# A change to a kernel

A Trainium2 kernel in raw Bass. Each change is traced through the code before it is run; then its result is given, and at the end why.

## The kernel

This version passes the check below. Parts that the changes do not touch are left out, as marked.

~~~python
import concourse.bass as bass
from concourse import mybir
from contextlib import ExitStack
def gnn_stack_kernel(
    nc, x, src, dst, edge_attr, W0, root, gamma, beta, W_l, W_r, att, bias1,
    gW0, gb0, gW1, gb1, gW2, gb2, W3, b3, out,
):
    fp32 = mybir.dt.float32
    bf16 = mybir.dt.bfloat16
    i32 = mybir.dt.int32
    ALU = mybir.AluOpType
    ACT = mybir.ActivationFunctionType
    AX = mybir.AxisListType.X
    P = 128
    N, F = x.shape
    E = src.shape[0]
    D = edge_attr.shape[1]
    KS = W0.shape[0]
    T = (N + P - 1) // P
    TF = N // P
    NR = N - TF * P
    J = 4
    S = 8
    SD = 4
    GE = J * P
    NG = -(-E // (GE * S)) * S
    IT = NG // S
    NB = -(-NG * J // P)
    CH = NB * P
# ... lines 30 to 35 left out
    BIG = 1.0e30
# ... lines 37 to 41 left out
    dst_rows = nc.dram_tensor("dst_rows", (CH * P,), fp32).ap()
    bounds_dram = nc.dram_tensor("bounds_dram", (NB * P // J * 2,), i32).ap()
    ctx = ExitStack()
    with ctx:
        def sb(name, shape, dt=fp32):
            return ctx.enter_context(nc.sbuf_tensor(name, shape, dt))
        def pb(name, cols):
            return ctx.enter_context(nc.psum_tensor(name, [P, cols], fp32))
        def sem(name):
            return ctx.enter_context(nc.semaphore(name))
        X = sb("X", [P, T * F])
        H = sb("H", [P, T * F])
        A = sb("A", [P, T * F])
        R = sb("R", [P, T * F])
        Q = sb("Q", [P, T * 3 * F], bf16)
        Xv, Hv, Av, Rv = (a[:, :].rearrange("p (t f) -> p t f", f=F) for a in (X, H, A, R))
        Qv = Q[:, :].rearrange("p (t s f) -> p t s f", s=3, f=F)
        srci = sb("srci", [P, CH], i32)
        dstf = sb("dstf", [P, CH])
        idx_ring = sb("idx_ring", [P, S * J], i32)
        gath = sb("gath", [P, S * J * P])
        bounds = sb("bounds", [1, NB * P // J * 2], i32)
        gath_spline = gath[:, :].rearrange("p (s j c) -> p s j c", s=S, j=J)[:, :, :, 0:F]
        gath_gat = gath[:, :].rearrange("p (s j c) -> p s j c", s=S, j=J)
        gath_sum = gath[:, :].bitcast(bf16).rearrange("p (s j c) -> p s j c", s=S, j=J)[:, :, :, 0:3 * F]
        ident = sb("ident", [P, P])
        ones = sb("ones", [P, P])
        iota_row = sb("iota_row", [P, P])
        tile_base = sb("tile_base", [P, T])
        node_no = sb("node_no", [P, T])
# ... lines 72 to 74 left out
        w_spline = sb("w_spline", [P, KS // 2 * F])
# ... lines 76 to 82 left out
        att_mat = sb("att_mat", [P, P])
        stage = sb("stage", [P, TG * P])
        hT = sb("hT", [P, TG * P])
        cnt = sb("cnt", [P, T])
        rdeg = sb("rdeg", [P, T])
        dinv = sb("dinv", [P, T])
        mx = sb("mx", [P, T])
        den = sb("den", [P, T])
# ... lines 91 to 97 stand in the diff
        raw_dst = A[:, 0:NB * P].bitcast(i32).rearrange("p (b e) -> p b e", b=NB)
        raw_src = A[:, NB * P:2 * NB * P].bitcast(i32).rearrange("p (b e) -> p b e", b=NB)
        rawf_dst = A[:, 2 * NB * P:3 * NB * P].rearrange("p (b e) -> p b e", b=NB)
        raw_att = R[:, 0:NB * P * D].rearrange("p (b e) -> p b e", b=NB)
# ... lines 102 to 123 stand in the diff
        raw_clear = sem("raw_clear")
        pool_const = sem("pool_const")
        pool_step = sem("pool_step")
        rows_float = sem("rows_float")
        rows_stored = sem("rows_stored")
# ... lines 129 to 132 left out
        bounds_loaded = sem("bounds_loaded")
        link_sem = sem("link_sem")
        node_act = sem("node_act")
        node_vec = sem("node_vec")
        layer_in = sem("layer_in")
# ... lines 138 to 145 stand in the diff
        bn_sum = sem("bn_sum")
        table_rows = sem("table_rows")
        table_ready = sem("table_ready")
        staged = sem("staged")
        prod_t = sem("prod_t")
# ... lines 151 to 154 left out
        idx_ready = [sem(f"idx_ready{s}") for s in range(S)]
        gathered = [sem(f"gathered{s}") for s in range(S)]
        slot_free = [sem(f"slot_free{s}") for s in range(S)]
        bc_ready = [sem(f"bc_ready{s}") for s in range(SD)]
        bc_free = [sem(f"bc_free{s}") for s in range(SD)]
# ... lines 160 to 181 stand in the diff
        block = ctx.enter_context(nc.Block())
        SPLINE, GAT, GCN, SAGE = 0, 1, 2, 5
        G_ROOT, G_GAT, G_GCN, G_SAGE = 0, NT, 2 * NT, 5 * NT
        def vec(k, cols=F):
            return vecs[:, k * F:k * F + cols]
        def over_tiles(ap):
            return ap.unsqueeze(1).to_broadcast([P, T, F])
        def over_features(ap):
            return ap.unsqueeze(2).to_broadcast([P, T, F])
        def wait_apart(eng, register, semaphore, target):
            eng.reg_mov(register, target)
            eng.wait_ge(loaded_edges, 16 * 9)
            eng.wait_ge(semaphore, register)
        def group_bounds(eng, i, regs):
            eng.load(regs, bounds[0:1, bass.ds(i * 2 * S, 2 * S)])
        def tiles(eng, regs, s):
# ... lines 198 to 203 stand in the diff
            for raw, lst in ((raw_dst, dst), (raw_src, src)):
                full = EB * P * P
                sp.dma_start(raw[:, 0:EB, :], lst[0:full].rearrange("(b r e) -> r b e", b=EB, r=P)).then_inc(loaded_edges, 16)
                sp.dma_start(raw[0:ER, EB, :], lst[full:full + ER * P].rearrange("(r e) -> r e", e=P)).then_inc(loaded_edges, 16)
                sp.dma_start(raw[ER:ER + 1, EB, 0:EL], lst[full + ER * P:E].rearrange("(r e) -> r e", r=1)).then_inc(loaded_edges, 16)
            ea = edge_attr.rearrange("e d -> (e d)")
            full = EB * P * P * D
            sp.dma_start(raw_att[:, 0:EB, :], ea[0:full].rearrange("(b r e) -> r b e", b=EB, r=P)).then_inc(loaded_edges, 16)
            sp.dma_start(raw_att[0:ER, EB, :], ea[full:full + ER * P * D].rearrange("(r e) -> r e", r=ER)).then_inc(loaded_edges, 16)
            sp.dma_start(raw_att[ER:ER + 1, EB, 0:EL * D], ea[full + ER * P * D:E * D].rearrange("(r e) -> r e", r=1)).then_inc(loaded_edges, 16)
            sp.dma_start(Xv[:, 0:TF, :], x[0:TF * P, :].rearrange("(t p) f -> p t f", p=P)).then_inc(loaded_nodes, 16)
            sp.dma_start(Xv[0:NR, TF, :], x[TF * P:N, :]).then_inc(loaded_nodes, 16)
            sp.wait_ge(rows_float, 1)
            sp.dma_start(dst_rows.rearrange("(b r e) -> r b e", b=NB, r=P), rawf_dst).then_inc(rows_stored, 16)
            sp.wait_ge(bounds_ready, 1)
# ... lines 219 to 228 stand in the diff
                            sp.wait_ge(bc_free[s % SD], i * (S // SD) + (s // SD + 1))
                            row = dst_rows[bass.ds(i * (S * GE) + s * GE, GE)]
                            sp.dma_start(dst_bc[:, s % SD, :],
# ... lines 232 to 253 stand in the diff
            sp.wait_ge(stored, 32)
        @block.gpsimd
        def _(pool):
            nc.gpsimd.memset(ident[:, :], 0.0).then_inc(pool_step, 1)
            nc.gpsimd.memset(ones[:, :], 1.0).then_inc(pool_step, 1)
            nc.gpsimd.iota(iota_row[:, :], [[1, P]], base=0, channel_multiplier=0,
                           allow_small_or_imprecise_dtypes=True).then_inc(pool_step, 1)
            nc.gpsimd.iota(tile_base[:, :], [[P, T]], base=0, channel_multiplier=0,
                           allow_small_or_imprecise_dtypes=True).then_inc(pool_step, 1)
            nc.gpsimd.iota(node_no[:, :], [[P, T]], base=0, channel_multiplier=1,
                           allow_small_or_imprecise_dtypes=True).then_inc(pool_step, 1)
            pool.wait_ge(pool_step, 5)
            nc.gpsimd.affine_select(out=ident[:, :], in_=ident[:, :], compare_op=ALU.not_equal, fill=1.0,
                                    base=0, pattern=[[-1, P]], channel_multiplier=1).then_inc(pool_const, 1)
            pool_count = pool.alloc_register("pool_count")
            def edge_pass(table, dest, done, tables_stored):
                wait_apart(pool, pool_count, table_ready, tables_stored)
                with pool.Fori(0, IT) as i:
                    for s in range(S):
                        wait_apart(pool, pool_count, idx_ready[s], (i + done + 1) * 16)
                        for j in range(J):
                            nc.gpsimd.indirect_dma_start(
                                out=dest[:, s, j, :], out_offset=None, in_=table,
                                in_offset=bass.IndirectOffsetOnAxis(ap=idx_ring[:, s * J + j:s * J + j + 1], axis=0),
                            ).then_inc(gathered[s], 16)
# ... lines 279 to 284 left out
        def _(act):
# ... lines 286 to 307 left out
            def stage_tiles(parts, first):
                K = sum(p.shape[2] for p in parts)
                to = stage[:, 0:TG * K].rearrange("p (t k) -> p t k", k=K)
                with act.Fori(0, NT) as i:
                    act.wait_ge(prod_t, i + (first + 1))
                    at = 0
                    for part in parts:
                        k = part.shape[2]
                        nc.scalar.activation(to[:, :, at:at + k], part[:, bass.ds(i * TG, TG), :], ACT.Copy).then_inc(staged, 1)
                        at += k
            regs = [act.alloc_register(f"act_bound{k}") for k in range(2 * S)]
            visit = act.alloc_register("act_visit")
# ... lines 320 to 332 stand in the diff
            node_step(bn[:, 3 * F:4 * F], bn[:, 3 * F:4 * F], ACT.Sqrt)
            node_step(H[:, :], H[:, :], ACT.Exp)
            layernorm_steps()
# ... lines 336 to 355 stand in the diff
                stage_tiles([Hv], layer * NT + G_GCN)
                act.wait_ge(split_ask, layer * 2 + 1)
                nc.scalar.activation(Qv[:, :, 0, :], Rv, ACT.Copy).then_inc(split_done, 1)
                act.wait_ge(split_ask, layer * 2 + 2)
                nc.scalar.activation(Qv[:, :, 1, :], Hv, ACT.Copy).then_inc(split_done, 1)
            layernorm_steps()
            node_step(Hv, Qv[:, :, 0, :], ACT.Copy)
            node_step(Rv, Qv[:, :, 1, :], ACT.Copy)
            act.wait_ge(layer_in, 6)
            stage_tiles([Av, Hv], G_SAGE)
        @block.tensor
        def _(pe):
# ... lines 368 to 372 left out
            for n, (rows, k) in enumerate(jobs):
                if n >= 2:
                    pe.wait_ge(set_e, n - 1)
                nc.tensor.transpose(psA[:, (n % 2) * 512:(n % 2) * 512 + P], rows, ident[:, :]).then_inc(set_t, 1)
            nc.tensor.transpose(psB[0:NB, 0:P], cmm[:, 0:NB], ident[:, :]).then_inc(set_t, 1)
            nc.tensor.transpose(psB[0:NB, 512:512 + P], cmm[:, NB:2 * NB], ident[:, :]).then_inc(set_t, 1)
            pe.wait_ge(loaded_params, 16 * 18)
            nc.tensor.transpose(psC[:, 0:F], w3_raw[:, :], ident[0:F, 0:F]).then_inc(set_t, 1)
            pe_count = pe.alloc_register("pe_count")
            def product(K, w, NW, first, parts=1, staged_before=None):
                with pe.Fori(0, NT) as i:
                    wait_apart(pe, pe_count, staged, i * parts + (staged_before + parts))
                    for k in range(TG):
                        ins = nc.tensor.transpose(psA[0:K, k * P:(k + 1) * P], stage[:, k * K:(k + 1) * K], ident[:, :])
                    ins.then_inc(prod_t, 1)
                    pe.wait_ge(prod_te, i + (first + 1))
                    for k in range(TG):
                        ins = nc.tensor.matmul(psB[:, k * NW:(k + 1) * NW], hT[0:K, k * P:(k + 1) * P], w, start=True, stop=True)
                    ins.then_inc(prod_m, 1)
            regs = [pe.alloc_register(f"pe_bound{k}") for k in range(2 * S)]
# ... lines 393 to 446 stand in the diff
                    group_bounds(pe, i, regs)
                    for s in range(S):
                        pe.wait_ge(gathered[s], (i + done + 1) * (16 * J))
                        with tiles(pe, regs, s):
                            pe.reg_add(visit, visit, 1)
                            pe.wait_ge(oh16_ready, visit)
                            for j in range(J):
                                for part in range(3):
                                    ins = nc.tensor.matmul(psD[:, 0:F], oh16v[:, j, :], gath_sum[:, s, j, part * F:(part + 1) * F],
                                                           start=(j == 0 and part == 0), stop=(j == J - 1 and part == 2))
                            ins.then_inc(sum16_ready, 1)
            with pe.Fori(0, 3) as layer:
                wait_apart(pe, pe_count, w_ready, layer + 1)
                with pe.Fori(0, NT) as i:
                    wait_apart(pe, pe_count, staged, layer * NT + i + (2 * NT + 1))
                    for k in range(TG):
                        ins = nc.tensor.transpose(psA[0:F, k * P:(k + 1) * P], stage[:, k * F:(k + 1) * F], ident[:, :])
                    ins.then_inc(prod_t, 1)
                    pe.wait_ge(prod_te, layer * NT + i + (G_GCN + 1))
                    for k in range(TG):
                        ins = nc.tensor.matmul(psB[:, k * F:(k + 1) * F], hT[0:F, k * P:(k + 1) * P], w_cur[:, :], start=True, stop=True)
                    ins.then_inc(prod_m, 1)
# ... lines 469 to 472 left out
        def _(dve):
            chain = [0]
            def link(ins):
                chain[0] += 1
                ins.then_inc(link_sem, 1)
                dve.wait_ge(link_sem, chain[0])
# ... lines 479 to 483 left out
            dve.wait_ge(loaded_edges, 16 * 9)
# ... lines 485 to 490 left out
            for n in range((2 + D) * NB):
# ... lines 492 to 495 left out
                if n < NB:
                    V.tensor_copy(dstf[:, at], ps).then_inc(set_e, 1)
# ... lines 498 to 503 left out
            link(V.tensor_scalar(hat[:, :, :, 0], hat[:, :, :, 1], -1.0, 1.0, ALU.mult, ALU.add))
# ... lines 505 to 507 left out
            V.tensor_reduce(bf[:, :, 0], psB[0:NB, 0:P].rearrange("b (g j) -> b g j", j=J), AX, ALU.min)
            link(V.tensor_reduce(bf[:, :, 1], psB[0:NB, 512:512 + P].rearrange("b (g j) -> b g j", j=J), AX, ALU.max))
            link(V.tensor_scalar(bf[:, :, 0], bf[:, :, 0], float(T * P - 1), None, ALU.min))
            link(V.tensor_tensor(bf[:, :, 1], bf[:, :, 1], bf[:, :, 0], ALU.max))
            link(V.tensor_copy(bnd_i[:, :], bnd_f[:, :]))
            link(V.tensor_scalar(bnd_i[:, :], bnd_i[:, :], 7, None, ALU.arith_shift_right))
# ... lines 514 to 519 stand in the diff
            link(V.memset(cnt[:, :], 0.0))
            for semaphore in slot_free + bc_free + [prod_t]:
                V.engine_nop().then_inc(semaphore, 1)
            asked = [0]
            def ask_act(ins):
                asked[0] += 1
                ins.then_inc(node_vec, 1)
                dve.wait_ge(node_act, asked[0])
            def layernorm_relu():
                link(V.tensor_reduce(s1[:, :], Xv, AX, ALU.add))
                link(V.tensor_scalar(s1[:, :], s1[:, :], 1.0 / F, None, ALU.mult))
                ask_act(V.tensor_tensor(Rv, Xv, over_features(s1[:, :]), ALU.subtract))
                link(V.tensor_reduce(s2[:, :], Hv, AX, ALU.add))
                ask_act(V.tensor_scalar(s2[:, :], s2[:, :], 1.0 / F, EPS, ALU.mult, ALU.add))
                link(V.reciprocal(s2[:, :], s2[:, :]))
                return V.scalar_tensor_tensor(Hv, Rv, 0.0, over_features(s2[:, :]), ALU.max, ALU.mult)
            regs = [dve.alloc_register(f"dve_bound{k}") for k in range(2 * S)]
            visit = dve.alloc_register("dve_visit")
            dve.reg_mov(visit, 0)
            def free_slot(s):
                V.engine_nop().then_inc(slot_free[s], 1)
            dve.wait_ge(loaded_nodes, 32)
            layernorm_relu().then_inc(table_rows, 1)
# ... lines 543 to 548 stand in the diff
                    col = i * (S * J) + s * J
                    h3 = hat[:, bass.ds(col, J), :, :]
                    V.tensor_tensor(hat2, h3[:, :, 1, :].unsqueeze(3).to_broadcast([P, J, 2, 2]),
                                    h3[:, :, 0, :].unsqueeze(2).to_broadcast([P, J, 2, 2]), ALU.mult).then_inc(hat2_ready, 1)
                    dve.wait_ge(hat2_ready, i * S + (s + 1))
                    V.tensor_tensor(hat8, h3[:, :, 2, :].unsqueeze(3).to_broadcast([P, J, 2, 4]),
                                    hat2.rearrange("p j a b -> p j (a b)").unsqueeze(2).to_broadcast([P, J, 2, 4]),
# ... lines 556 to 574 stand in the diff
                    V.tensor_copy(hT[0:K, :], psA[0:K, 0:TG * P]).then_inc(prod_te, 1)
                    dve.wait_ge(prod_m, i + first + 1)
                    evac(i)
            link(V.engine_nop())
            link(V.tensor_scalar(s1[:, :], cnt[:, :], 1.0, None, ALU.max))
            V.reciprocal(rdeg[:, :], s1[:, :])
            ask_act(V.tensor_scalar(s2[:, :], cnt[:, :], 1.0, None, ALU.add))
            V.reciprocal(dinv[:, :], s2[:, :])
            link(V.engine_nop())
            link(V.tensor_tensor(Av, Av, over_features(rdeg[:, :]), ALU.mult))
            def root_out(i):
                at = Av[:, bass.ds(i * TG, TG), :]
                V.tensor_tensor(at, at, psB[:, 0:TG * F].rearrange("p (t f) -> p t f", f=F), ALU.add)
            product_steps(G_ROOT, F, root_out)
            link(V.engine_nop())
            V.tensor_reduce(bn[:, 0:F], Av.rearrange("p t f -> p f t"), AX, ALU.add).then_inc(bn_ask, 1)
# ... lines 591 to 595 left out
            V.tensor_reduce(bn[:, F:2 * F], Hv.rearrange("p t f -> p f t"), AX, ALU.add).then_inc(bn_ask, 1)
# ... lines 597 to 604 left out
            link(V.scalar_tensor_tensor(A[:, :], A[:, :], 0.0, H[:, :], ALU.max, ALU.add))
            link(V.scalar_tensor_tensor(X[:, :], A[:, :], -1.0, X[:, :], ALU.add, ALU.add))
            layernorm_relu().then_inc(layer_in, 1)
            def gat_out(i):
                ps = psB[:, 0:TG * 2 * F].rearrange("p (t a f) -> p t a f", a=2, f=F)
                V.tensor_copy(Av[:, bass.ds(i * TG, TG), :], ps[:, :, 0, :])
                V.tensor_copy(Rv[:, bass.ds(i * TG, TG), :], ps[:, :, 1, :])
            product_steps(G_GAT, F, gat_out)
            V.engine_nop().then_inc(table_rows, 1)
            link(V.engine_nop())
            link(V.tensor_tensor(H[:, :], A[:, :], R[:, :], ALU.add))
            link(V.scalar_tensor_tensor(H[:, :], H[:, :], SLOPE, H[:, :], ALU.mult, ALU.max))
            link(V.tensor_tensor(Hv, Hv, over_tiles(vec(ATT)), ALU.mult))
# ... lines 618 to 651 stand in the diff
            link(V.tensor_tensor(X[:, :], X[:, :], A[:, :], ALU.add))
            link(V.tensor_tensor(Xv, Xv, over_tiles(vec(B1)), ALU.add))
            layernorm_relu().then_inc(layer_in, 1)
            dve.reg_mov(visit, 0)
            def sum_pass():
                with dve.Fori(0, IT) as i:
                    group_bounds(dve, i, regs)
                    for s in range(S):
                        col = i * (S * J) + s * J
                        with tiles(dve, regs, s) as t:
                            dve.reg_add(visit, visit, 1)
                            V.scalar_tensor_tensor(oh16v, iota_row[:, :].unsqueeze(1).to_broadcast([P, J, P]),
                                                   tile_base[:, bass.ds(t, 1)],
                                                   dstf[:, bass.ds(col, J)].unsqueeze(2).to_broadcast([P, J, P]),
                                                   ALU.add, ALU.is_equal).then_inc(oh16_ready, 1)
                            dve.wait_ge(sum16_ready, visit)
# ... lines 668 to 670 left out
            with dve.Fori(0, 3) as layer:
                count = [0]
                def layer_link(ins):
                    count[0] += 1
                    ins.then_inc(layer_sem, 1)
                    dve.wait_ge(layer_sem, layer * LINKS + count[0])
                V.tensor_copy(w_cur[:, :], w_gcn[:, bass.ds(layer * F, F)]).then_inc(w_ready, 1)
# ... lines 678 to 682 left out
                V.engine_nop().then_inc(split_ask, 1)
                dve.wait_ge(split_done, layer * 2 + 1)
                V.tensor_tensor(Hv, Rv, Qv[:, :, 0, :], ALU.subtract).then_inc(split_ask, 1)
                dve.wait_ge(split_done, layer * 2 + 2)
# ... lines 687 to 699 left out
            V.tensor_tensor(Qv[:, :, 2, :], Rv, Qv[:, :, 1, :], ALU.subtract).then_inc(table_rows, 1)
# ... lines 701 to 704 left out
            V.tensor_tensor(Av, Av, over_features(rdeg[:, :]), ALU.mult).then_inc(layer_in, 1)
# ... lines 706 to 709 left out
            V.engine_nop().then_inc(out_ready, 1)
# ... lines 711 to 728 left out
~~~

## The check

Each version is built for the chip and then run in the instruction-level simulator with its race detector on. The run must end, and the outputs must be finite and agree with the reference within bounds. A version can fail by a data race, a semaphore race, a deadlock, NaN or inf, wrong values, a read of memory that it has not written, or a refusal by the build. The simulator fills memory that was never written with NaN and refuses most reads of bytes that still belong to an earlier tile.

## Change 1, to the kernel above

~~~diff
--- before.py
+++ after.py
@@ -91,7 +91,6 @@
         s1 = sb("s1", [P, T])
         s2 = sb("s2", [P, T])
         bn = sb("bn", [P, 4 * F])
-        small = sb("small", [P, 8])
         cmm = sb("cmm", [P, 2 * NB])
         bnd_f = sb("bnd_f", [NB, 2 * P // J])
         bnd_i = sb("bnd_i", [NB, 2 * P // J], i32)
@@ -102,22 +101,37 @@
         rawf_src = H[:, 0:NB * P].rearrange("p (b e) -> p b e", b=NB)
         wmin = H[:, NB * P:2 * NB * P].rearrange("p (b e) -> p b e", b=NB)
         hat = Q[:, 0:NG * J * D * 4].bitcast(fp32).rearrange("p (c d w) -> p c d w", d=D, w=2)
-        z = R[:, 0:J * KS * F].rearrange("p (j k f) -> p j k f", j=J, k=KS)
-        o = J * KS * F
+        z = R[:, 0:2 * J * KS * F].rearrange("p (w j c) -> p w j c", w=2, j=J)
+        o = 2 * J * KS * F
         oh32 = R[:, o:o + GE].rearrange("p (j n) -> p j n", j=J)
-        zt = R[:, o + GE:o + 2 * GE]
-        hat2 = R[:, o + 2 * GE:o + 2 * GE + 4 * J].rearrange("p (j a b) -> p j a b", a=2, b=2)
-        hat8 = R[:, o + 2 * GE + 4 * J:o + 2 * GE + 12 * J].rearrange("p (j a b) -> p j a b", a=2, b=4)
+        zs = R[:, o + GE:o + 2 * GE]
+        zt = R[:, o + 2 * GE:o + 3 * GE]
+        o += 3 * GE
+        hat2 = R[:, o:o + 4 * J].rearrange("p (j a b) -> p j a b", a=2, b=2)
+        hat8 = R[:, o + 4 * J:o + 12 * J].rearrange("p (j a b) -> p j a b", a=2, b=4)
         Q32 = Q[:, :].bitcast(fp32)
         dst_bc = Q32[:, 0:SD * GE].rearrange("p (s e) -> p s e", s=SD)
-        oT, neg, sT, em, pr, prT = (Q32[:, (SD + k) * GE:(SD + k + 1) * GE] for k in range(6))
-        xr_t = Q32[:, (SD + 6) * GE:(SD + 6) * GE + P].rearrange("p (a f) -> p a f", a=2)
+        o = SD * GE
+        oT = Q32[:, o:o + 4 * GE]
+        neg = Q32[:, o + 4 * GE:o + 5 * GE]
+        sT = Q32[:, o + 5 * GE:o + 7 * GE]
+        o += 7 * GE
+        em, pr, prT = (Q32[:, o + k * GE:o + (k + 1) * GE] for k in range(3))
+        xr_t = Q32[:, o + 3 * GE:o + 3 * GE + P].rearrange("p (a f) -> p a f", a=2)
+        floor = sb("floor", [P, 1])
+        neg_max = sb("neg_max", [P, 1])
+        diff = sb("diff", [P, 1])
+        gmax = sb("gmax", [P, 1])
+        edge_count = sb("edge_count", [P, 4])
+        decay = sb("decay", [P, 4])
+        row_sum = sb("row_sum", [P, 4])
         oh16 = sb("oh16", [P, GE], bf16)
         oh16v = oh16[:, :].rearrange("p (j n) -> p j n", j=J)
         psA = pb("psA", 1024)
         psB = pb("psB", 1024)
-        psC = pb("psC", 512)
-        psD = pb("psD", 512)
+        psCD = pb("psCD", 1024)
+        psC, psD = psCD[:, 0:512], psCD[:, 512:1024]
+        psE = pb("psE", 1024)
         loaded_edges = sem("loaded_edges")
         loaded_nodes = sem("loaded_nodes")
         loaded_params = sem("loaded_params")
@@ -138,8 +152,6 @@
         layer_sem = sem("layer_sem")
         split_ask = sem("split_ask")
         split_done = sem("split_done")
-        mask_ready = sem("mask_ready")
-        att_sum = sem("att_sum")
         oh16_ready = sem("oh16_ready")
         sum16_ready = sem("sum16_ready")
         bn_ask = sem("bn_ask")
@@ -160,22 +172,29 @@
         hat2_ready = sem("hat2_ready")
         hat8_ready = sem("hat8_ready")
         z_ready = sem("z_ready")
+        oh_ready = [sem(f"oh_ready{j}") for j in range(J)]
+        oh_used = [sem(f"oh_used{j}") for j in range(J)]
+        zs_ready = sem("zs_ready")
+        zsT_ready = sem("zsT_ready")
         zt_ready = sem("zt_ready")
-        zt_moved = sem("zt_moved")
-        oh_ready = sem("oh_ready")
-        sum_ready = sem("sum_ready")
+        spline_sum = sem("spline_sum")
+        spline_added = sem("spline_added")
+        mask_ready = sem("mask_ready")
         xr_ready = sem("xr_ready")
         s_ready = sem("s_ready")
-        relu_ready = sem("relu_ready")
-        copy_ready = sem("copy_ready")
+        sT_ready = sem("sT_ready")
         e_ready = sem("e_ready")
+        neg_ready = sem("neg_ready")
         gmax_ready = sem("gmax_ready")
         new_max = sem("new_max")
         diff_ready = sem("diff_ready")
-        scale_ready = sem("scale_ready")
+        max_kept = sem("max_kept")
         p_ready = sem("p_ready")
         pT_ready = sem("pT_ready")
         pT_moved = sem("pT_moved")
+        att_sum = sem("att_sum")
+        att_added = sem("att_added")
+        visits_init = sem("visits_init")
         layer_done = sem("layer_done")
         out_ready = sem("out_ready")
         stored = sem("stored")
@@ -198,6 +217,21 @@
             lo = eng.snap(regs[2 * s], min_val=0, max_val=T - 1)
             hi = eng.snap(regs[2 * s + 1], min_val=1, max_val=T)
             return eng.Fori(lo, hi)
+        def registers(eng, name, n):
+            regs = [eng.alloc_register(f"{name}{k}") for k in range(n)]
+            for r in regs:
+                eng.reg_mov(r, 0)
+            return regs
+        def shift(eng, regs, value):
+            for k in range(len(regs) - 1, 0, -1):
+                eng.reg_mov(regs[k], regs[k - 1])
+            eng.reg_mov(regs[0], value)
+        def turn(eng, reg, step, size):
+            eng.reg_alu(reg, reg, step, ALU.add)
+            eng.reg_alu(reg, reg, size - 1, ALU.bitwise_and)
+        def ring(eng, reg, width, size):
+            return bass.ds(eng.snap(reg, min_val=0, max_val=size - width), width)
+        LAG = 4
         @block.sync
         def _(sp):
             sp.wait_ge(raw_clear, 1)
@@ -219,10 +253,10 @@
             sp.dma_start(bounds_dram.rearrange("(b g) -> b g", b=NB), bnd_i[:, :]).then_inc(bounds_stored, 16)
             sp.wait_ge(bounds_stored, 16)
             sp.dma_start(bounds[:, :], bounds_dram.rearrange("(a g) -> a g", a=1)).then_inc(bounds_loaded, 16)
-            def edge_pass(done, with_dst=False):
+            def edge_pass(done, early, with_dst=False):
                 with sp.Fori(0, IT) as i:
                     for s in range(S):
-                        sp.wait_ge(slot_free[s], i + (done + 1))
+                        sp.wait_ge(slot_free[s], i + (done + 1 + (early if s >= LAG else 0)))
                         sp.dma_start(idx_ring[:, s * J:(s + 1) * J],
                                      srci[:, bass.ds(i * (S * J) + s * J, J)]).then_inc(idx_ready[s], 16)
                         if with_dst:
@@ -232,22 +266,22 @@
                                          row.rearrange("(a e) -> a e", a=1).to_broadcast([P, GE])).then_inc(bc_ready[s % SD], 16)
             sp.wait_ge(table_rows, 1)
             sp.dma_start(spline_tab.rearrange("(t p) f -> p t f", p=P), Hv).then_inc(table_ready, 16)
-            edge_pass(SPLINE * IT)
+            edge_pass(SPLINE * IT, 1)
             sp.wait_ge(table_rows, 2)
             rows = gat_tab.rearrange("(t p) (a f) -> p t a f", p=P, a=2)
             for a in range(2):
                 sp.dma_start(rows[:, :, a, :], Av).then_inc(table_ready, 16)
             sp.wait_ge(rows_stored, 16)
-            edge_pass(GAT * IT, with_dst=True)
+            edge_pass(GAT * IT, 2, with_dst=True)
             split_rows = sum_tab.rearrange("(t p) c -> p t c", p=P)
             Qrows = Q[:, :].rearrange("p (t c) -> p t c", t=T)
             with sp.Fori(0, 3) as layer:
                 sp.wait_ge(table_rows, layer + 3)
                 sp.dma_start(split_rows, Qrows).then_inc(table_ready, 16)
-                edge_pass(layer * IT + GCN * IT)
+                edge_pass(layer * IT + GCN * IT, 2)
             sp.wait_ge(table_rows, 6)
             sp.dma_start(split_rows, Qrows).then_inc(table_ready, 16)
-            edge_pass(SAGE * IT)
+            edge_pass(SAGE * IT, 2)
             sp.wait_ge(out_ready, 1)
             sp.dma_start(out[0:TF * P, :].rearrange("(t p) f -> p t f", p=P), Xv[:, 0:TF, :]).then_inc(stored, 16)
             sp.dma_start(out[TF * P:N, :], Xv[0:NR, TF, :]).then_inc(stored, 16)
@@ -320,13 +354,27 @@
             act.reg_mov(visit, 0)
             layernorm_steps()
             act.wait_ge(bounds_loaded, 16)
+            psum_at = act.alloc_register("act_psum_at")
+            act.reg_mov(psum_at, 0)
+            col = act.alloc_register("act_col")
+            act.reg_mov(col, 0)
+            def spline_visit():
+                act.reg_add(visit, visit, 1)
+                old = ring(act, psum_at, GE, 2 * GE)
+                act.wait_ge(oh_used[J - 1], visit)
+                nc.scalar.activation(edge_count[:, ring(act, col, 1, 4)], psE[:, ring(act, psum_at, 1, GE + 1)], ACT.Copy)
+                nc.scalar.activation(zs, psA[:, old], ACT.Copy).then_inc(zs_ready, 1)
+                act.wait_ge(zsT_ready, visit)
+                nc.scalar.activation(zt, psB[:, 0:GE], ACT.Copy).then_inc(zt_ready, 1)
+                turn(act, psum_at, GE, 2 * GE)
+                turn(act, col, 1, 4)
             with act.Fori(0, IT) as i:
                 group_bounds(act, i, regs)
                 for s in range(S):
                     with tiles(act, regs, s):
-                        act.reg_add(visit, visit, 1)
-                        act.wait_ge(zt_ready, visit)
-                        nc.scalar.activation(zt, psA[:, 0:GE], ACT.Copy).then_inc(zt_moved, 1)
+                        spline_visit()
+            with act.Fori(0, 2):
+                spline_visit()
             node_step(s2[:, :], s2[:, :], ACT.Sqrt)
             stage_tiles([Hv], G_ROOT)
             node_step(A[:, :], H[:, :], ACT.Square)
@@ -336,20 +384,30 @@
             act.wait_ge(layer_in, 1)
             stage_tiles([Hv], G_GAT)
             act.reg_mov(visit, 0)
+            old_at = act.alloc_register("act_old_at")
+            act.reg_mov(old_at, 0)
+            act.reg_mov(col, 3)
+            def gat_visit(t):
+                act.reg_add(visit, visit, 1)
+                act.wait_ge(mask_ready, visit)
+                act.wait_ge(s_ready, visit)
+                nc.scalar.activation(xr_t, Rv[:, bass.ds(t, 1), :].to_broadcast([P, 2, F]), ACT.Copy).then_inc(xr_ready, 1)
+                act.wait_ge(pT_ready, visit)
+                nc.scalar.activation(prT, psC[:, 0:GE], ACT.Copy).then_inc(pT_moved, 1)
+                act.wait_ge(diff_ready, visit)
+                c = ring(act, col, 1, 4)
+                nc.scalar.activation(decay[:, c], diff[:, :], ACT.Exp)
+                nc.scalar.activation(pr, em, ACT.Exp, bias=neg_max[:, :], accum_out=row_sum[:, c]).then_inc(p_ready, 1)
+                nc.scalar.activation(neg, oT[:, ring(act, old_at, GE, 4 * GE)], ACT.Copy, bias=-BIG, scale=BIG).then_inc(neg_ready, 1)
+                turn(act, old_at, GE, 4 * GE)
+                turn(act, col, 1, 4)
             with act.Fori(0, IT) as i:
                 group_bounds(act, i, regs)
                 for s in range(S):
                     with tiles(act, regs, s) as t:
-                        act.reg_add(visit, visit, 1)
-                        act.wait_ge(mask_ready, visit)
-                        nc.scalar.activation(xr_t, Rv[:, bass.ds(t, 1), :].to_broadcast([P, 2, F]), ACT.Copy).then_inc(xr_ready, 1)
-                        act.wait_ge(s_ready, visit)
-                        nc.scalar.activation(sT[0:F, :], psA[0:F, 0:GE], ACT.Relu).then_inc(relu_ready, 1)
-                        act.wait_ge(diff_ready, visit)
-                        nc.scalar.activation(small[:, 3:4], small[:, 2:3], ACT.Exp).then_inc(scale_ready, 1)
-                        nc.scalar.activation(pr, em, ACT.Exp, bias=small[:, 1:2], accum_out=small[:, 4:5]).then_inc(p_ready, 1)
-                        act.wait_ge(pT_ready, visit)
-                        nc.scalar.activation(prT, psC[:, 0:GE], ACT.Copy).then_inc(pT_moved, 1)
+                        gat_visit(t)
+            with act.Fori(0, LAG) as t:
+                gat_visit(t)
             layernorm_steps()
             with act.Fori(0, 3) as layer:
                 act.wait_ge(layer_in, layer + 2)
@@ -393,54 +451,95 @@
             visit = pe.alloc_register("pe_visit")
             pe.reg_mov(visit, 0)
             pe.wait_ge(bounds_loaded, 16)
+            psum_at, sum_at = (pe.alloc_register(f"pe_{n}") for n in ("psum_at", "sum_at"))
+            pe.reg_mov(psum_at, GE)
+            pe.reg_mov(sum_at, 0)
+            def spline_visit(w):
+                pe.reg_add(visit, visit, 1)
+                new = ring(pe, psum_at, GE, 2 * GE)
+                count = ring(pe, psum_at, 1, GE + 1)
+                done = ring(pe, sum_at, F, GE + F)
+                for j in range(J):
+                    pe.wait_ge(oh_ready[j], visit)
+                    nc.tensor.matmul(psA[:, new], oh32[:, j, :], z[:, w, j, :], start=(j == 0), stop=(j == J - 1))
+                    nc.tensor.matmul(psE[:, count], oh32[:, j, :], ones[:, 0:1], start=(j == 0),
+                                     stop=(j == J - 1)).then_inc(oh_used[j], 1)
+                    if j == 0:
+                        pe.wait_ge(zs_ready, visit)
+                        for k in range(KS // 2):
+                            ins = nc.tensor.transpose(psB[:, k * P:(k + 1) * P], zs[:, k * P:(k + 1) * P], ident[:, :])
+                        ins.then_inc(zsT_ready, 1)
+                    if j == 1:
+                        pe.wait_ge(zt_ready, visit)
+                        for k in range(KS // 2):
+                            ins = nc.tensor.matmul(psCD[:, done], zt[:, k * P:(k + 1) * P], w_spline[:, k * F:(k + 1) * F],
+                                                   start=(k == 0), stop=(k == KS // 2 - 1))
+                        ins.then_inc(spline_sum, 1)
+                turn(pe, psum_at, GE, 2 * GE)
+                turn(pe, sum_at, GE, 2 * GE)
+            pe.wait_ge(visits_init, 1)
             with pe.Fori(0, IT) as i:
                 group_bounds(pe, i, regs)
                 for s in range(S):
                     pe.wait_ge(z_ready, i * S + (s + 1))
                     with tiles(pe, regs, s):
-                        pe.reg_add(visit, visit, 1)
-                        pe.wait_ge(oh_ready, visit)
-                        for k in range(KS // 2):
-                            for j in range(J):
-                                ins = nc.tensor.matmul(psA[:, k * P:(k + 1) * P], z[:, j, 2 * k:2 * k + 2, :].rearrange("p a f -> p (a f)"),
-                                                       oh32[:, j, :], start=(j == 0), stop=(j == J - 1))
-                        ins.then_inc(zt_ready, 1)
-                        for j in range(J):
-                            nc.tensor.matmul(psC[:, 0:1], oh32[:, j, :], ones[:, 0:1], start=(j == 0), stop=(j == J - 1))
-                        pe.wait_ge(zt_moved, visit)
-                        for k in range(KS // 2):
-                            ins = nc.tensor.matmul(psD[:, 0:F], zt[:, k * P:(k + 1) * P], w_spline[:, k * F:(k + 1) * F],
-                                                   start=(k == 0), stop=(k == KS // 2 - 1))
-                        ins.then_inc(sum_ready, 1)
+                        spline_visit(s % 2)
+            with pe.Fori(0, 2):
+                spline_visit(0)
             product(F, w_root[:, :], F, G_ROOT, staged_before=0)
             for n in range(2):
                 pe.wait_ge(bn_ask, n + 1)
                 nc.tensor.matmul(psC[:, 0:F], ones[:, :], bn[:, n * F:(n + 1) * F], start=True, stop=True).then_inc(bn_sum, 1)
             product(F, w_gat[:, :], 2 * F, G_GAT, staged_before=NT)
             pe.reg_mov(visit, 0)
+            next_visit = pe.alloc_register("pe_next_visit")
+            pair_at = pe.alloc_register("pe_pair_at")
+            old_at = pe.alloc_register("pe_old_at")
+            onehot_at = pe.alloc_register("pe_onehot_at")
+            pe.reg_mov(pair_at, GE)
+            pe.reg_mov(old_at, 0)
+            pe.reg_mov(onehot_at, GE)
+            slots = registers(pe, "pe_slot", LAG)
+            def gat_visit(s):
+                pe.reg_add(visit, visit, 1)
+                pe.reg_add(next_visit, visit, 1)
+                shift(pe, slots, s * J * P)
+                pair = ring(pe, pair_at, GE, 2 * GE)
+                pe.wait_ge(xr_ready, visit)
+                pe.wait_ge(sT_ready, visit)
+                nc.tensor.matmul(psA[:, pair], xr_t.rearrange("p a f -> p (a f)"), oT[:, ring(pe, onehot_at, GE, 4 * GE)], start=True, stop=False)
+                for j in range(J):
+                    o = pe.snap(pair_at, min_val=0, max_val=GE)
+                    ins = nc.tensor.matmul(psA[:, bass.ds(o + j * P, P)], gath_gat[:, s, j, :], ident[:, :],
+                                           start=False, stop=(j == J - 1))
+                ins.then_inc(s_ready, 1)
+                pe.wait_ge(p_ready, visit)
+                for j in range(J):
+                    ins = nc.tensor.transpose(psC[:, j * P:(j + 1) * P], pr[:, j * P:(j + 1) * P], ident[:, :])
+                ins.then_inc(pT_ready, 1)
+                pe.wait_ge(sT_ready, next_visit)
+                pe.wait_ge(gmax_ready, visit)
+                nc.tensor.matmul(psB[:, 0:GE], att_mat[:, :], sT[:, ring(pe, old_at, GE, 2 * GE)],
+                                 start=True, stop=True).then_inc(e_ready, 1)
+                pe.wait_ge(pT_moved, visit)
+                pe.wait_ge(att_added, visit)
+                for j in range(J):
+                    o = pe.snap(slots[3], min_val=0, max_val=(S - 1) * J * P)
+                    ins = nc.tensor.matmul(psD[:, 0:F], prT[:, j * P:(j + 1) * P], gath[:, bass.ds(o + j * P, F)],
+                                           start=(j == 0), stop=(j == J - 1))
+                ins.then_inc(att_sum, 1)
+                turn(pe, pair_at, GE, 2 * GE)
+                turn(pe, old_at, GE, 2 * GE)
+                turn(pe, onehot_at, GE, 4 * GE)
+            pe.wait_ge(visits_init, 2)
             with pe.Fori(0, IT) as i:
                 group_bounds(pe, i, regs)
                 for s in range(S):
                     pe.wait_ge(gathered[s], (i + (GAT * IT + 1)) * (16 * J))
                     with tiles(pe, regs, s):
-                        pe.reg_add(visit, visit, 1)
-                        pe.wait_ge(xr_ready, visit)
-                        nc.tensor.matmul(psA[:, 0:GE], xr_t.rearrange("p a f -> p (a f)"), oT, start=True, stop=False)
-                        for j in range(J):
-                            ins = nc.tensor.matmul(psA[:, j * P:(j + 1) * P], gath_gat[:, s, j, :], ident[:, :], start=False, stop=(j == J - 1))
-                        ins.then_inc(s_ready, 1)
-                        pe.wait_ge(relu_ready, visit)
-                        pe.wait_ge(copy_ready, visit)
-                        nc.tensor.matmul(psB[:, 0:GE], att_mat[:, :], sT, start=True, stop=True).then_inc(e_ready, 1)
-                        pe.wait_ge(p_ready, visit)
-                        for j in range(J):
-                            ins = nc.tensor.transpose(psC[:, j * P:(j + 1) * P], pr[:, j * P:(j + 1) * P], ident[:, :])
-                        ins.then_inc(pT_ready, 1)
-                        pe.wait_ge(pT_moved, visit)
-                        for j in range(J):
-                            ins = nc.tensor.matmul(psD[:, 0:F], prT[:, j * P:(j + 1) * P], gath_gat[:, s, j, 0:F],
-                                                   start=(j == 0), stop=(j == J - 1))
-                        ins.then_inc(att_sum, 1)
+                        gat_visit(s)
+            with pe.Fori(0, LAG):
+                gat_visit(0)
             pe.reg_mov(visit, 0)
             def sum_pass(done):
                 with pe.Fori(0, IT) as i:
@@ -514,6 +613,8 @@
             V.tensor_scalar(bi[:, :, 1], bi[:, :, 1], 1, None, ALU.add).then_inc(bounds_ready, 1)
             dve.wait_ge(set_t, (2 + D) * NB + 3)
             V.tensor_copy(w3[:, :], psC[:, 0:F])
+            V.memset(floor[0:F, :], 0.0)
+            V.memset(floor[F:P, :], -3.0e38)
             V.tensor_scalar(att_mat[0:F, :], att_col[0:F, 0:1].to_broadcast([F, P]), 1.0 - SLOPE, None, ALU.mult)
             V.tensor_scalar(att_mat[F:P, :], att_col[F:P, 0:1].to_broadcast([F, P]), SLOPE, None, ALU.mult)
             V.tensor_scalar(pad_mask[:, :], node_no[:, T - 1:T], float(N), None, ALU.is_lt)
@@ -543,6 +644,36 @@
             dve.wait_ge(rows_stored, 16)
             link(V.memset(A[:, :], 0.0))
             dve.wait_ge(bounds_loaded, 16)
+            V.memset(edge_count[:, :], 0.0)
+            for a in (psA, psCD, psE):
+                V.memset(a[:, :], 0.0)
+            for semaphore in oh_used + [spline_sum, spline_added]:
+                V.engine_nop().then_inc(semaphore, 1)
+            V.engine_nop().then_inc(visits_init, 1)
+            then = registers(dve, "dve_tile", 5)
+            sum_at, cnt_at = (dve.alloc_register(f"dve_{n}") for n in ("sum_at", "cnt_at"))
+            dve.reg_mov(sum_at, GE)
+            dve.reg_mov(cnt_at, 3)
+            def spline_visit(t, chunk_col):
+                dve.reg_add(visit, visit, 1)
+                shift(dve, then, t)
+                for j in range(J):
+                    dve.wait_ge(oh_used[j], visit)
+                    if chunk_col is None:
+                        V.memset(oh32[:, j, :], 0.0).then_inc(oh_ready[j], 1)
+                    else:
+                        V.tensor_scalar(oh32[:, j, :], iota_row[:, :], tile_base[:, bass.ds(t, 1)],
+                                        dstf[:, bass.ds(chunk_col + j, 1)], ALU.add, ALU.is_equal).then_inc(oh_ready[j], 1)
+                dve.wait_ge(spline_sum, visit)
+                dve.wait_ge(spline_added, visit)
+                u = dve.snap(then[2], min_val=0, max_val=T - 1)
+                o_t, c_t = Av[:, bass.ds(u, 1), :], cnt[:, bass.ds(u, 1)]
+                V.tensor_tensor(o_t, o_t, psCD[:, ring(dve, sum_at, F, GE + F)].unsqueeze(1), ALU.add)
+                V.tensor_tensor(c_t, c_t, edge_count[:, ring(dve, cnt_at, 1, 4)], ALU.add).then_inc(spline_added, 1)
+                turn(dve, sum_at, GE, 2 * GE)
+                turn(dve, cnt_at, 1, 4)
+            def give_back(s):
+                free_slot((s - LAG) % S)
             with dve.Fori(0, IT) as i:
                 group_bounds(dve, i, regs)
                 for s in range(S):
@@ -556,19 +687,17 @@
                                     ALU.mult).then_inc(hat8_ready, 1)
                     dve.wait_ge(hat8_ready, i * S + (s + 1))
                     dve.wait_ge(gathered[s], (i + 1) * (16 * J))
-                    V.tensor_tensor(z, gath_spline[:, s, :, :].unsqueeze(2).to_broadcast([P, J, KS, F]),
+                    V.tensor_tensor(z[:, s % 2, :, :].rearrange("p j (k f) -> p j k f", f=F),
+                                    gath_spline[:, s, :, :].unsqueeze(2).to_broadcast([P, J, KS, F]),
                                     hat8.rearrange("p j a b -> p j (a b)").unsqueeze(3).to_broadcast([P, J, KS, F]),
                                     ALU.mult).then_inc(z_ready, 1)
                     with tiles(dve, regs, s) as t:
-                        dve.reg_add(visit, visit, 1)
-                        V.scalar_tensor_tensor(oh32, iota_row[:, :].unsqueeze(1).to_broadcast([P, J, P]),
-                                               tile_base[:, bass.ds(t, 1)],
-                                               dstf[:, bass.ds(col, J)].unsqueeze(2).to_broadcast([P, J, P]),
-                                               ALU.add, ALU.is_equal).then_inc(oh_ready, 1)
-                        dve.wait_ge(sum_ready, visit)
-                        V.tensor_tensor(Av[:, bass.ds(t, 1), :], Av[:, bass.ds(t, 1), :], psD[:, 0:F].unsqueeze(1), ALU.add)
-                        V.tensor_tensor(cnt[:, bass.ds(t, 1)], cnt[:, bass.ds(t, 1)], psC[:, 0:1], ALU.add)
-                    free_slot(s)
+                        spline_visit(t, col)
+                    give_back(s)
+            with dve.Fori(0, 2) as t:
+                spline_visit(t, None)
+            for s in range(LAG):
+                give_back(s)
             def product_steps(first, K, evac):
                 with dve.Fori(0, NT) as i:
                     dve.wait_ge(prod_t, i + (first + 2))
@@ -618,34 +747,70 @@
             V.memset(den[:, :], 1.0)
             link(V.tensor_reduce(mx[:, :], Hv, AX, ALU.add))
             dve.wait_ge(table_ready, 48)
+            V.memset(neg, -BIG)
+            for a in (psA, psB, psCD):
+                V.memset(a[:, :], 0.0)
+            V.memset(pr, 0.0)
+            V.memset(decay[:, :], 1.0)
+            V.memset(row_sum[:, :], 0.0)
+            V.memset(oT, 0.0)
+            for semaphore in (s_ready, sT_ready, e_ready, p_ready, neg_ready, att_sum):
+                V.engine_nop().then_inc(semaphore, 1)
+            V.engine_nop().then_inc(visits_init, 1)
+            link(V.engine_nop())
             dve.reg_mov(visit, 0)
+            for r in then:
+                dve.reg_mov(r, 0)
+            onehot_at, old_at, col4 = (dve.alloc_register(f"dve_{n}") for n in ("onehot_at", "old_at", "col4"))
+            dve.reg_mov(onehot_at, GE)
+            dve.reg_mov(old_at, 0)
+            dve.reg_mov(col4, 1)
+            def gat_visit(t, row):
+                dve.reg_add(visit, visit, 1)
+                shift(dve, then, t)
+                onehot, old = ring(dve, onehot_at, GE, 4 * GE), ring(dve, old_at, GE, 2 * GE)
+                if row is None:
+                    V.tensor_scalar(oT[:, onehot], dst_bc[:, 0, :], -2.0, None, ALU.is_equal).then_inc(mask_ready, 1)
+                else:
+                    V.tensor_scalar(oT[:, onehot], row, node_no[:, bass.ds(t, 1)], None, ALU.is_equal).then_inc(mask_ready, 1)
+                dve.wait_ge(s_ready, visit)
+                V.tensor_scalar(sT[:, old], psA[:, old], floor[:, 0:1], None, ALU.max).then_inc(sT_ready, 1)
+                dve.wait_ge(loaded_edges, 16 * 9)
+                dve.wait_ge(neg_ready, visit)
+                dve.wait_ge(e_ready, visit)
+                V.tensor_tensor_reduce(out=em, in0=psB[:, 0:GE], in1=neg, scale=1.0,
+                                       scalar=-3.0e38, op0=ALU.add, op1=ALU.max, accum_out=gmax[:, :]).then_inc(gmax_ready, 1)
+                dve.wait_ge(gmax_ready, visit)
+                m_t = mx[:, bass.ds(dve.snap(then[2], min_val=0, max_val=T - 1), 1)]
+                V.tensor_scalar(neg_max[:, :], gmax[:, :], m_t, -1.0, ALU.max, ALU.mult).then_inc(new_max, 1)
+                dve.wait_ge(new_max, visit)
+                V.tensor_tensor(diff[:, :], m_t, neg_max[:, :], ALU.add).then_inc(diff_ready, 1)
+                dve.wait_ge(att_sum, visit)
+                u = dve.snap(then[4], min_val=0, max_val=T - 1)
+                c = ring(dve, col4, 1, 4)
+                l_t, o_t = den[:, bass.ds(u, 1)], Av[:, bass.ds(u, 1), :]
+                V.scalar_tensor_tensor(l_t, l_t, decay[:, c], row_sum[:, c], ALU.mult, ALU.add)
+                V.scalar_tensor_tensor(o_t, o_t, decay[:, c], psD[:, 0:F].unsqueeze(1), ALU.mult, ALU.add).then_inc(att_added, 1)
+                dve.wait_ge(diff_ready, visit)
+                V.tensor_scalar(m_t, neg_max[:, :], -1.0, None, ALU.mult).then_inc(max_kept, 1)
+                turn(dve, onehot_at, GE, 4 * GE)
+                turn(dve, old_at, GE, 2 * GE)
+                turn(dve, col4, 1, 4)
             with dve.Fori(0, IT) as i:
                 group_bounds(dve, i, regs)
                 for s in range(S):
                     dve.wait_ge(bc_ready[s % SD], (i * (S // SD) + (s // SD + 1)) * 16)
-                    row = dst_bc[:, s % SD, :]
                     with tiles(dve, regs, s) as t:
-                        dve.reg_add(visit, visit, 1)
-                        node = node_no[:, bass.ds(t, 1)]
-                        V.tensor_scalar(neg, row, node, -BIG, ALU.not_equal, ALU.mult)
-                        V.tensor_scalar(oT, row, node, None, ALU.is_equal).then_inc(mask_ready, 1)
-                        dve.wait_ge(s_ready, visit)
-                        V.tensor_copy(sT[F:P, :], psA[F:P, 0:GE]).then_inc(copy_ready, 1)
-                        dve.wait_ge(loaded_edges, 16 * 9)
-                        dve.wait_ge(e_ready, visit)
-                        V.tensor_tensor_reduce(out=em, in0=psB[:, 0:GE], in1=neg, scale=1.0, scalar=-3.0e38,
-                                               op0=ALU.add, op1=ALU.max, accum_out=small[:, 0:1]).then_inc(gmax_ready, 1)
-                        dve.wait_ge(gmax_ready, visit)
-                        m_t, l_t, o_t = mx[:, bass.ds(t, 1)], den[:, bass.ds(t, 1)], Av[:, bass.ds(t, 1), :]
-                        V.tensor_scalar(small[:, 1:2], small[:, 0:1], m_t, -1.0, ALU.max, ALU.mult).then_inc(new_max, 1)
-                        dve.wait_ge(new_max, visit)
-                        V.tensor_tensor(small[:, 2:3], m_t, small[:, 1:2], ALU.add).then_inc(diff_ready, 1)
-                        dve.wait_ge(att_sum, visit)
-                        V.tensor_scalar(m_t, small[:, 1:2], -1.0, None, ALU.mult)
-                        V.scalar_tensor_tensor(l_t, l_t, small[:, 3:4], small[:, 4:5], ALU.mult, ALU.add)
-                        V.scalar_tensor_tensor(o_t, o_t, small[:, 3:4], psD[:, 0:F].unsqueeze(1), ALU.mult, ALU.add)
+                        gat_visit(t, dst_bc[:, s % SD, :])
                     V.engine_nop().then_inc(bc_free[s % SD], 1)
-                    free_slot(s)
+                    give_back(s)
+            with dve.Fori(0, LAG) as t:
+                gat_visit(t, None)
+            for s in range(LAG):
+                give_back(s)
+            dve.reg_add(visit, visit, 1)
+            dve.wait_ge(loaded_edges, 16 * 9)
+            dve.wait_ge(neg_ready, visit)
             link(V.engine_nop())
             link(V.reciprocal(s1[:, :], den[:, :]))
             link(V.tensor_tensor(Av, Av, over_features(s1[:, :]), ALU.mult))
~~~

### Trace

1. Hunks in order.
   - SBUF: `small` goes. `z` gets two halves, `zs` is new, `oT` has 4 slots, `sT` has 2, and seven small tensors appear.
   - PSUM: `psA`, `psB`, `psCD` and `psE`, each 1024 columns.
   - Semaphores: per-chunk `oh_ready`/`oh_used`, `zs_ready`, `zsT_ready`, `spline_sum`, `neg_ready`, `sT_ready`, `att_added`, `visits_init` and others.
   - Helpers `registers`, `shift`, `turn`, `ring`, and `LAG = 4`.
   - SP: `early` is added to the slot waits.
   - ACT, PE, DVE: skewed `spline_visit` with 2 drain trips and `gat_visit` with 4; `give_back` replaces `free_slot` in these two passes.

2. Space. PSUM: 4 x 1024 fp32 = 16384 bytes per partition, exactly the 16 KiB (8 banks) the Trainium skill gives. `xr_t` holds 2F = P columns, so F = 64; `hat8` gives KS = 8. `R` needs 4096 + 1536 + 48 = 5680 of T*64 columns, so T must be at least 89. `Q32` needs 2048 + 3584 + 1536 + 128 = 7296 of T*96, so T at least 76. N is not printed, so this stays an open risk. New SBUF tensors are 64 bytes against 32 removed.

3. Slot counts. Does `give_back` of slot (s-4)%8 hand out a slot too early? Every slot starts at 1. In spline i=0, s=0 gives slot 4, making 2, and SP waits there for 0+0+1+1 = 2. Slot 0 at i=1 needs 2, given at i=0, s=4. After the tail loop, slots 0-3 hold IT+1 and slots 4-7 hold IT+2. GAT at i=0 on slot 4 needs IT+3, reached by the give at s=0. After GAT slots 4-7 hold 2*IT+3, and GCN at i=0 needs 2*IT+1+2. The counts agree, and DVE at s=0..3 never needs slots 4-7, so there is no cycle.

4. Spline banks. PE visit 1 writes `psA`/`psE` at 512 and ACT visit 1 reads 0, the zeroed bank. ACT v waits `oh_used[J-1]` >= v, which is the initial 1 plus PE v-1. PE v+1 overwrites the bank ACT v read, and PE v has already waited `zs_ready` >= v, issued after the `edge_count` copy. `psB`: PE v waited `zt_ready` >= v before going on. `psCD`: PE v+1 writes the bank DVE v read; it needs `oh_ready[0]` >= v+1, whose instruction follows the adds of v on DVE. Different banks are in use at once, so no collision.

5. Spline buffers. Can DVE overwrite `z[s%2]` under PE? At chunk s the last DVE visit V belongs to s-1, and it waited for `oh_used[j]` >= V, so PE finished V-1. The bounds steps (min, then max with it, then +1 on the upper end) give each chunk a visit, so chunk s-2 is finished. `zs` is rewritten after `zsT_ready`; `zt` at v+1 after `oh_used[3]` >= v+1, which follows PE v's product at j==1.

6. Spline values. PE v aggregates chunk v, ACT v copies v-1, PE v multiplies v-1, and DVE v with `spline_sum` >= v adds v-2 to `then[2]`. Count column: ACT v writes (v-1)%4; DVE starts at 3, so it reads (v-2)%4. At v=1 it reads zeroed column 3 and zeroed `psCD` at 512; at v=2 the product comes from zeros. The layout also holds: `oh32` as stationary against 512 columns (k f) gives [node, kf], and 128-column transposes match `w_spline`'s old pairs. Two drains add V-1 and V. The read-modify-write on one tile waits on `spline_added`.

7. GAT scores. `psA`: PE v=1 writes 512, DVE v=2 reads 512 after `s_ready` >= 2. PE v waits `sT_ready` >= v, so DVE v-1 has read the bank being reused. `sT`: PE v reads what DVE v wrote, waiting `sT_ready` >= v+1 (`next_visit`), offsets both starting at 0. PE v overwrites `psB` after `gmax_ready` >= v, and DVE v read it after `e_ready` >= v. `floor` gives max with 0 on the first F partitions and max with -3e38 on the rest, matching the removed Relu and copy.

8. Masks. DVE v writes `oT` slot v%4 and PE reads v%4; ACT v reads (v-1)%4 into `neg`, consumed by DVE v+1 as the mask of chunk v-1. The reduce at v holds scores of v-2, with `neg` from ACT v-1, mask v-2. They agree. BIG*1 - BIG = 0 and BIG*0 - BIG = -BIG. Slot v-4 was read by ACT v-3, covered by `neg_ready`. ACT v rewrites `neg` only after `diff_ready` >= v, past the reduce. `em`, `neg_max` and `diff` are rewritten in v+1 after `neg_ready` >= v+1, ACT's last step.

9. Softmax state. `m_t` is `then[2]`, chunk v-2. ACT column is (v+2)%4; DVE v reads v%4, written by ACT v-2 for chunk v-4, and `u` is `then[4]`. PE v-1 waited `p_ready` >= v-1, which is ACT v-2. At v=1 and 2 DVE finds decay 1 and sum 0; at v=3 ACT v=1 gave exp(-1e30 - m) = 0 and decay exp(0) = 1. Is the `m_t` write stale for v+1? The Trainium skill warns that DRAIN does not protect a same-engine read-after-write; here the wait on `gmax_ready` >= v+1 comes from a later DVE instruction, after several intervening ones.

10. Probabilities and gathered rows. PE v transposes chunk v-3 and uses `slots[3]`, visit v-3's slot. ACT rewrites `pr` after `pT_ready` and `prT` after PE's earlier product in program order. At the end of chunk s, DVE visit V has `att_sum` >= V, so PE V-1 used slot V-4; slot s-4's last visit is at most V-4. The give is safe. At v=2, 3 PE reads slot 0 with zero `prT`, already gathered and finite.

11. Cycle check. PE v waits `att_added` >= v, incremented by DVE v after `att_sum` >= v, met by PE v-1. DVE v needs only PE v-1 and ACT v-1 before that. ACT v needs `pT_ready` >= v, which PE v increments before any wait on `pT_moved`. No cycle.

12. Initial increments share semaphores across engines. PE waits `visits_init` first; ACT's first `p_ready` and `neg_ready` increments follow `mask_ready` >= 1, issued after DVE's nops. Each threshold has one possible source order.

13. Tails. GAT's fourth drain consumes chunk V at V+4. The closing `neg_ready` wait is V+5, the initial 1 plus V+4. PE's last product still reads `prT`, but the next `Q` write follows `split_ask` after the next layer's `prod_m`, later in PE order.

14. Operands. Every new DVE instruction takes at most one PSUM tensor, PSUM writes are fp32, and Pool touches no PSUM. Largest columns reached at a register-held offset: 512+384+128 = 1024 in `psA`, and 3584+384+64 in `gath`. Snaps come after `shift` and before `turn`.

15. Weighing: the riskiest access is PE's late read of a gathered slot, closed by `att_sum` >= V before `give_back`. What remains is the unseen T against `R` and the register count. A pass is forecast.

Verdict before the run: it passes the check (chance of passing: 80 in 100).

### Result

The version passed the check.

## Why change 1 passed

A near version failed with a data race:

~~~text
RaceCondition: Single-core race (core 0)
READ(A) without proper synchronization with prior op WRITE(A) which is DVE instruction #519, but this READ is only synchronized with DVE instructions through #518.
Prior Instruction I-5519 : DVE TensorTensor out=[dt.float32@A_set:R[DVE_tmp_5524][[6272, 128], [1, 64]]] in=[dt.float32@A_set:R[DVE_tmp_5524][[6272, 128], [1, 64]], dt.float32@psCD_set:R[DVE_tmp_5528][[1024, 128], [1, 64]]] op=AluOpType.add  update:S[spline_added]++1
[cut]
~~~

From that version to this one:

~~~diff
--- before.py
+++ after.py
@@ -648,5 +648,5 @@
             for a in (psA, psCD, psE):
                 V.memset(a[:, :], 0.0)
-            for semaphore in oh_used + [spline_sum]:
+            for semaphore in oh_used + [spline_sum, spline_added]:
                 V.engine_nop().then_inc(semaphore, 1)
             V.engine_nop().then_inc(visits_init, 1)
@@ -666,8 +666,9 @@
                                         dstf[:, bass.ds(chunk_col + j, 1)], ALU.add, ALU.is_equal).then_inc(oh_ready[j], 1)
                 dve.wait_ge(spline_sum, visit)
+                dve.wait_ge(spline_added, visit)
                 u = dve.snap(then[2], min_val=0, max_val=T - 1)
                 o_t, c_t = Av[:, bass.ds(u, 1), :], cnt[:, bass.ds(u, 1)]
-                V.tensor_tensor(o_t, o_t, psCD[:, ring(dve, sum_at, F, GE + F)].unsqueeze(1), ALU.add).then_inc(spline_added, 1)
-                V.tensor_tensor(c_t, c_t, edge_count[:, ring(dve, cnt_at, 1, 4)], ALU.add)
+                V.tensor_tensor(o_t, o_t, psCD[:, ring(dve, sum_at, F, GE + F)].unsqueeze(1), ALU.add)
+                V.tensor_tensor(c_t, c_t, edge_count[:, ring(dve, cnt_at, 1, 4)], ALU.add).then_inc(spline_added, 1)
                 turn(dve, sum_at, GE, 2 * GE)
                 turn(dve, cnt_at, 1, 4)
@@ -808,4 +809,7 @@
             for s in range(LAG):
                 give_back(s)
+            dve.reg_add(visit, visit, 1)
+            dve.wait_ge(loaded_edges, 16 * 9)
+            dve.wait_ge(neg_ready, visit)
             link(V.engine_nop())
             link(V.reciprocal(s1[:, :], den[:, :]))
~~~

The easiest place to break was the running sum in `spline_visit`, where consecutive visits may add into the same tile of `A`. In the kernel before the change, visit v+1 waited for `sum_ready`. PE raised it after `oh_ready` of v+1, which DVE issued behind the adds of v. The skewed version waits for `spline_sum` >= v+1, which is the initial 1 plus PE's visit v. PE's visit v needed only one-hots that DVE issued before the adds of v, so nothing in that chain covers those adds.

The near version incremented `spline_added` but did not wait on it in the visit. The message names the unordered write as the DVE add of `psCD` into `A`, and says that the READ is synchronized only through #518. The reader is not named; likely it is the next visit's add.

This version adds `dve.wait_ge(spline_added, visit)`, seeds the semaphore with 1, and puts the increment on the later `cnt` add. Visit v therefore needs 1 + (v-1) increments, and both sums are covered. The message shows that the check asks for a semaphore between this write and the read. The Trainium skill's page on VectorE warns of a read on the same engine: the DRAIN does not make a read-after-write there safe, and AWS's compiler treats it as needing a semaphore.

On a chip. No chip run of this version is shown, and a pass in the simulator leaves that open.

The trace in hindsight. The forecast was right. Step 6 decided it, in one sentence: "The read-modify-write on one tile waits on `spline_added`". It did not work out that `spline_sum` leaves the previous add uncovered. Step 2's open doubt about T closes: the message prints a row of 6272 for `A`, so T is 98, above both 89 and 76. The pass also settles the register count for this build. Step 13's account of the next `Q` write rested on left-out lines.

To carry over. When a loop is skewed so that a consumer waits for the previous trip's product, check whether that older threshold still covers the engine's own last write to an accumulator, and whether the added semaphore is waited on, seeded and attached to the last write.
